# A change to a kernel

A Trainium2 kernel in raw Bass. Each change is traced through the code before it is run; then its result is given, and at the end why.

## The kernel

This version passes the check below. Parts that the changes do not touch are left out, as marked.

~~~python
from contextlib import ExitStack
import concourse.bass as bass
from concourse import mybir
P = 128
ALU = mybir.AluOpType
ACT = mybir.ActivationFunctionType
AX = mybir.AxisListType
F32 = mybir.dt.float32
BF16 = mybir.dt.bfloat16
I32 = mybir.dt.int32
U32 = mybir.dt.uint32
class Steps:
# ... lines 13 to 42 left out
def wait(eng, sem, value):
    if not (isinstance(value, int) and value <= 0):
        eng.wait_ge(sem, value)
# ... lines 46 to 123 left out
def norm_and_project(nc, x_dram, xn_dram, mask_dram, kbias_dram, w, shared, load_ahead, x_space, qs_dram, ks_dram, vs_dram, ffn_dram, B, T, C, HEADS,
# ... lines 125 to 130 left out
    CH = TT * P
    NT = B * T // P
    HT = NT // B
    N = B * T // CH
    NB = N // B
    D = C // HEADS
    E = w["Wr"].shape[1]
# ... lines 138 to 539 left out
def attention(nc, qs_dram, ks_dram, vs_dram, kbias_dram, mask_dram, att_dram, slots_dram, x_dram, xn_dram, ffn_dram, gamma, x1_dram,
# ... lines 541 to 644 left out
    TT, NCH, NQB = 4, KT // 4, NQ // B
# ... lines 646 to 670 left out
    rows_in = sem("c_rows_in")
# ... lines 672 to 687 left out
    with nc.Block() as block:
        @block.sync
        def _(sp):
# ... lines 691 to 705 left out
            def rows(m, qb):
# ... lines 707 to 710 left out
                for hh in range(HQ):
                    sp.dma_start(qa[rest_at[hh]:rest_at[hh] + 3, m % 2, hh, qb * QB:(qb + 1) * QB].rearrange("c (t n) -> c t n", n=P),
                                 mT[12 * hh:12 * hh + 12, :]).then_inc(rows_in, 16)
# ... lines 714 to 796 left out
        def _(pe):
# ... lines 798 to 811 left out
            for kind, n, a, hh in steps:
# ... lines 813 to 829 left out
                elif kind == "score":
# ... lines 831 to 833 left out
                    if hh == 0 and (a == 0 or groups[a - 1][0] != qb):
                        pe.wait_ge(rows_in, (n * NB + qb + 1) * 64)
# ... lines 836 to 877 left out
        def _(dve):
# ... lines 879 to 949 left out
            for j, (kind, n, a, hh) in enumerate(steps):
# ... lines 951 to 986 left out
                elif kind == "rows":
                    dve.wait_ge(mturn_ok, n * NB + a + 1)
                    wait(dve, rows_in, (n * NB + a) * 64)
# ... lines 990 to 1008 left out
def join_and_project(nc, x_dram, xn_dram, att_dram, ffn_dram, gamma, x1_dram, rows_dram, turned_dram, wqkv, router_w, ahead, QT, KT,
# ... lines 1010 to 1014 left out
    CH = TT * P
    NCH = T // CH
# ... lines 1017 to 1028 left out
    NR, E = prob.shape[1], prob.shape[2]
# ... lines 1030 to 1037 left out
    pl = ps("e_pl", [P, NR, E])
# ... lines 1039 to 1056 left out
    N = B * NCH
# ... lines 1058 to 1275 left out
def landmarks_and_kernel3(nc, QL, KL, KS, KTb, Vb, VTb, qbd, KT, V1, tbd, second_e3t, e_bias, comb, rank, picked, ends, ahead, place, share, GR, TOPG, TOPK, SCALE, T, M, D, NPR, ctx):
# ... lines 1277 to 1302 left out
    NR, E = comb.shape[1], comb.shape[2]
    EG = E // GR
    eb = sb("r_eb", [P, E])
    sc = sb("r_sc", [P, NR, E])
    tmp = sb("r_tmp", [P, 2, NR, E])
    gs = sb("r_gs", [P, NR, GR])
    s1 = sb("r_s1", [P, NR])
# ... lines 1310 to 1312 left out
    keep = sb("r_keep", [P, E, NR])
    fours = sb("r_fours", [P, NR], I32)
    steps_ = sb("r_steps", [P, NR])
    one_e = sb("r_one_e", [P, E])
    total, until = (sb(f"r_{n}", [P, E, NR]) for n in ("total", "until"))
    full, start = (sb(f"r_{n}", [P, E]) for n in ("full", "start"))
    by = sb("r_by", [P, NR, E])
    placef = sb("r_placef", [P, NR])
# ... lines 1321 to 1338 left out
    with nc.Block() as block:
# ... lines 1340 to 1343 left out
        def _(pool):
# ... lines 1345 to 1371 left out
            step(nc.gpsimd.iota(fours[:], pattern=[[P, NR]], base=0, channel_multiplier=0))
# ... lines 1373 to 1494 left out
        def _(dve):
# ... lines 1496 to 1510 left out
            def group_scores():
                dve.wait_ge(r_in, 16)
                both(tt, sc[:], comb[:], eb[:].unsqueeze(1).to_broadcast([P, NR, E]), ALU.add)
# ... lines 1514 to 1525 left out
            def count(val, n, items):
                for i0 in items:
                    for after in (True, False):
# ... lines 1529 to 1533 left out
                        for l, i, cols in part:
                            me = val[:, :, i:i + 1].to_broadcast([P, NR, cols.stop - cols.start])
# ... lines 1536 to 1541 left out
            def choose_groups():
# ... lines 1543 to 1545 left out
                both(tt, groups, groups, rank[:, 1, :, 0:GR].unsqueeze(3).to_broadcast([P, NR, GR, EG]), ALU.mult)
# ... lines 1547 to 1575 left out
            def count_tiles():
                both(tt, total[:], until[:, :, NR - 1:NR].to_broadcast([P, E, NR]),
                     steps_[:].unsqueeze(1).to_broadcast([P, E, NR]), ALU.is_gt)
                both(nc.vector.tensor_reduce, full[:], total[:], AX.X, ALU.add)
                both(nc.vector.tensor_tensor_scan, ends[:], one_e[:], full[:], 0.0, ALU.mult, ALU.add)
                both(tt, start[:], ends[:], full[:], ALU.subtract)
                both(ts, start[:], start[:], float(P), None, ALU.mult)
                both(tt, ahead[:], ahead[:], over(start[:], NR), ALU.add)
            def of_choice(dst, val, k):
                both(nc.vector.scalar_tensor_tensor, by[:], rank[:, 0], float(k), val, ALU.is_equal, ALU.mult)
                both(nc.vector.tensor_reduce, dst, by[:], AX.X, ALU.add)
            def find_places(k):
                of_choice(placef[:], ahead[:].rearrange("p e t -> p t e"), k)
                both(nc.vector.tensor_copy, place[:, k], placef[:])
            def route(n, bm, r):
                if n == 0:
                    group_scores()
                elif n == 1:
                    choose_groups()
                elif n < 2 + E // 2:
                    count(sc[:], E, [2 * (n - 2)])
                elif n == 2 + E // 2:
                    pick()
                elif n == 3 + E // 2:
                    weights()
                elif n == COUNT:
                    count_ahead()
                elif n == COUNT + 1:
                    count_tiles()
                elif n == COUNT + 2:
                    find_places(0)
                elif n == COUNT + 3:
                    of_choice(share[:, 0], comb[:], 0)
                    lanes.join(0)
            def shift_marks(n, bm, r):
                if n == 0:
                    dve.wait_ge(s2_ok, 1)
                    mark_step(nc.vector.tensor_reduce(mx[:], marks, AX.X, ALU.max))
                    tt(d2[:], marks, over(mx[:], M), ALU.subtract).then_inc(d_ok, 1)
            def normalise_marks(n, bm, r):
                if n == 0:
                    dve.wait_ge(e_ok, 1)
                    mark_step(nc.vector.tensor_reduce(sm[:], e2[:], AX.X, ALU.add))
                    mark_step(nc.vector.reciprocal(sm[:], sm[:]))
                    tt(e2[:], e2[:], over(sm[:], M), ALU.mult).then_inc(k2_ok, 1)
                elif n == 1:
                    dve.wait_ge(cs_ok, 1)
                    mark_step(nc.vector.tensor_reduce(cm[:], marks, AX.X, ALU.max))
                    nc.vector.reciprocal(cm[:], cm[:]).then_inc(cm_ok, 1)
            def maximum(n, bm, r):
                s = r % 2
                for h in range(2):
                    wait(dve, s3_ok, n * 2 + (h + 1))
                    nc.vector.tensor_reduce(nmh[:, s, h:h + 1], p3[:, h * HT:(h + 1) * HT], AX.X, ALU.max,
                                            negate=True).then_inc(mh_ok, 1)
                wait(dve, ex_ok, n * 2 - 2)
                wait(dve, mh_ok, n * 2 + 2)
                nc.vector.tensor_tensor(nmx[:, s:s + 1], nmh[:, s, 0:1], nmh[:, s, 1:2], ALU.min).then_inc(mx_ok, 1)
            def take_values(n, bm, r):
                wait(dve, u_ok, n + 1)
                wait(dve, w_ok, n)
                nc.vector.tensor_copy(ttb[:], pu[:]).then_inc(uc_ok, 1)
            def divide(n, bm, r):
                s = r % 2
                if n == 0:
                    dve.wait_ge(c_ok, 1)
                wait(dve, ex_ok, n * 2 + 2)
                nc.vector.tensor_tensor(rs[:, s:s + 1], sums[:, r, 0:1], sums[:, r, 1:2], ALU.add).then_inc(rs_ok, 1)
                wait(dve, rs_ok, n * 2 + 1)
                nc.vector.reciprocal(rs[:, s:s + 1], rs[:, s:s + 1]).then_inc(rs_ok, 1)
                wait(dve, rs_ok, n * 2 + 2)
                wait(dve, w_ok, n + 1)
                nc.vector.tensor_scalar(tsc[:], pw[:, 0:32], rs[:, s:s + 1], None, ALU.mult).then_inc(ts_ok, 1)
                wait(dve, ts_ok, n + 1)
                dst = tbd[:, bass.ds(n, 1), :][:, 0]
                nc.vector.tensor_tensor(dst.rearrange("p (h d) -> p h d", h=2), tsc[:].rearrange("p (h d) -> p h d", h=2),
                                        over(bmask[:], 16), ALU.mult).then_inc(o_ok, 1)
            staggered(dve, NPR, DEPTH, [(2, take_counts), (2, normalise_marks), (1, maximum), (1, shift_marks), (4, divide), (3, take_values), (2, route)], 4)
def scatter(nc, dst, index, src):
    return nc.gpsimd.indirect_dma_start(out=dst, out_offset=bass.IndirectOffsetOnAxis(ap=index.bitcast(U32), axis=0), in_=src,
                                        in_offset=None)
def inverse(nc, KTb, Vb, VTb, tbd, W, comb, rank, ends, ahead, place, share, owner, rows_dram, xrows, slots_dram, early, TOPK, NPR, ITERS,
            ctx):
    sb = lambda name, shape, dt=F32: ctx.enter_context(nc.sbuf_tensor(name, shape, dt))
# ... lines 1660 to 1665 stand in the diff
    eye = sb("i_eye", [P, M])
    eyes = sb("i_eyes", [P, 3, M])
    NR, E = comb.shape[1], comb.shape[2]
    NT = owner.shape[1]
    C = xrows.shape[2] - 16
    chain = sem("r_chain2")
    tiles_i = sb("r_tiles_i", [1, NT], I32)
    tiles_f = sb("r_tiles_f", [1, NT])
    by = sb("r_by2", [P, NR, E])
    placef = sb("r_placef2", [P, NR])
    before = sb("r_before", [1, NT, E])
    ownerf = sb("r_ownerf", [1, NT])
    consts, share_ok, tag_ok, sent = (sem(f"r_{n}") for n in ("consts2", "share_ok", "tag_ok", "sent"))
    chain_p = sem("r_chain_p")
    pm = ps("i_pm", [P, 2 * NG, 4 * P])
    pq = pm[:, :, 0:4 * M].rearrange("p b (k m) -> p b k m", m=M)
    id0, eye_ok, mm_ok, dv_ok, ac_ok, w_ok = (
        sem(f"i_{n}") for n in ("id0", "eye_ok", "mm_ok", "dv_ok", "ac_ok", "w_ok"))
    rows_in = [sem(f"r_rows_in{i}") for i in range(2)]
    with nc.Block() as block:
        @block.sync
        def _(sp):
            for i, part in enumerate((slice(0, NR // 4), slice(NR // 4, NR))):
                sp.dma_start(xrows[:, part, 0:C], rows_dram.rearrange("(n p) c -> p n c", p=P)[:, part]).then_inc(rows_in[i], 16)
        @block.gpsimd
        def _(pool):
            nc.gpsimd.memset(eye[:], 0.0).then_inc(id0, 1)
            for h in range(2):
                pool.wait_ge(id0, h + 1)
                nc.gpsimd.affine_select(out=eye[:], in_=eye[:], compare_op=ALU.not_equal, fill=1.0, base=-h * M,
                                        pattern=[[-1, M]], channel_multiplier=1).then_inc(id0, 1)
            pool.wait_ge(id0, 3)
            for i, v in enumerate((7.0, 15.0, 13.0)):
                nc.gpsimd.tensor_scalar(eyes[:, i, :], eye[:], v, None, ALU.mult).then_inc(eye_ok, 1)
            step = Steps(pool, chain_p)
            step(nc.gpsimd.iota(tiles_i[:], pattern=[[1, NT]], base=0, channel_multiplier=0))
            nc.gpsimd.tensor_copy(tiles_f[:], tiles_i[:]).then_inc(consts, 1)
            nc.gpsimd.memset(xrows[:, :, C:], 0.0).then_inc(tag_ok, 1)
            pool.wait_ge(tag_ok, 1)
            for k in range(-(-early // NR)):
                if k:
                    pool.wait_ge(sent, 16 * k * NR)
                nc.gpsimd.iota(xrows[:].bitcast(I32)[:, :, C:C + 1], pattern=[[P * TOPK, NR], [1, 1]], base=k,
                               channel_multiplier=TOPK).then_inc(tag_ok, 1)
                wait(pool, share_ok, k)
# ... lines 1711 to 1716 stand in the diff
            pool.wait_ge(sent, 16 * early)
        @block.tensor
        def _(pe):
            def iteration(it):
                plan = ((KTb, Vb), (Vb, KTb), (At, X), (At, X), (VTb, B3), (B3, VTb))
                for i, (lhs, rhs) in enumerate(plan):
                    for g in range(NG):
                        dv = {0: 0, 1: 0, 2: 1, 3: 2, 4: 3, 5: 3}[i]
                        ac = {0: 0, 1: 0, 2: 1, 3: 1, 4: 1, 5: 1}[i]
                        if dv == 0:
                            wait(pe, dv_ok, it * (3 * NG))
                            wait(pe, ac_ok, it * (3 * NG))
                        else:
                            pe.wait_ge(dv_ok, it * (3 * NG) + ((dv - 1) * NG + g + 1))
                            pe.wait_ge(ac_ok, it * (3 * NG) + ((ac - 1) * NG + g + 1))
                        if i == 5:
                            pe.wait_ge(dv_ok, it * (3 * NG) + (2 * NG + g + 1))
                        for k in range(4):
                            n = g * 4 + k
                            for h in two:
                                mm = nc.tensor.matmul(pq[h, (i % 2) * NG + g, k, :], lhs[h, n, :], rhs[h, n, :],
                                                      start=True, stop=True, tile_position=(h.start, h.start))
                        mm.then_inc(mm_ok, 1)
            for it in range(ITERS):
                iteration(it)
            pe.wait_ge(ac_ok, ITERS * 3 * NG)
            pe.wait_ge(dv_ok, ITERS * 3 * NG)
            for n in range(NPR):
                for h in two:
                    mm = nc.tensor.matmul(pm[h, 0, n * 32:(n + 1) * 32], VTb[h, n, :], tbd[h, n, :], start=True, stop=True,
                                          tile_position=(h.start, h.start))
            mm.then_inc(w_ok, 1)
        @block.scalar
        def _(act):
            for it in range(ITERS):
                for i, dst, scale in ((1, At, 1.0), (4, Vb, 0.25), (5, VTb, 0.25)):
                    for g in range(NG):
                        act.wait_ge(mm_ok, it * (6 * NG) + (i * NG + g + 1))
                        nc.scalar.activation(dst[:, g * 4:g * 4 + 4, :], pq[:, (i % 2) * NG + g], ACT.Copy,
                                             scale=scale).then_inc(ac_ok, 1)
            act.wait_ge(w_ok, 1)
            nc.scalar.copy(W[:].rearrange("p n e -> p (n e)"), pm[:, 0]).then_inc(ac_ok, 1)
            act.wait_ge(ac_ok, ITERS * 3 * NG + 1)
        @block.vector
        def _(dve):
            dve.wait_ge(eye_ok, 3)
            lanes = Lanes(dve, chain, 2)
            tt, ts = nc.vector.tensor_tensor, nc.vector.tensor_scalar
            def both(operation, *operands):
                lanes.join(1)
                lanes(0, operation, *operands)
                lanes.last[1] = lanes.last[0]
            def of_choice(dst, val, k):
                both(nc.vector.scalar_tensor_tensor, by[:], rank[:, 0], float(k), val, ALU.is_equal, ALU.mult)
                both(nc.vector.tensor_reduce, dst, by[:], AX.X, ALU.add)
            def find_place_and_share(k):
                of_choice(placef[:], ahead[:].rearrange("p e t -> p t e"), k)
                both(nc.vector.tensor_copy, place[:, k], placef[:])
                of_choice(share[:, k], comb[:], k)
                lanes.join(0)
                dve.sem_inc(share_ok, 1)
            def compare_owners():
                dve.wait_ge(consts, 1)
                both(tt, before[:], ends[0:1, :].unsqueeze(1).to_broadcast([1, NT, E]), over(tiles_f[:], E), ALU.is_le)
            def find_owners():
                both(nc.vector.tensor_reduce, ownerf[:], before[:], AX.X, ALU.add)
                both(ts, ownerf[:], ownerf[:], float(E - 1), None, ALU.min)
                both(nc.vector.tensor_copy, owner[:], ownerf[:])
                lanes.join(0)
            def polynomial(it, i, dst, e):
                for g in range(NG):
                    dve.wait_ge(mm_ok, it * (6 * NG) + (i * NG + g + 1))
                    nc.vector.scalar_tensor_tensor(dst[:, g * 4:g * 4 + 4, :], pq[:, (i % 2) * NG + g], -1.0,
                                                   eyes[:, e:e + 1, :].to_broadcast([P, 4, M]), ALU.mult,
                                                   ALU.add).then_inc(dv_ok, 1)
            for it in range(ITERS):
                for i, dst, e in ((0, X, 0), (2, X, 1), (3, B3, 2)):
                    polynomial(it, i, dst, e)
                if it + 1 < TOPK:
                    find_place_and_share(it + 1)
                elif it + 1 == TOPK:
                    compare_owners()
                elif it == TOPK:
                    find_owners()
def kernel1(nc, QT, KS, W, wproj, x1_dram, load_ahead, place, share, xrows, slots_dram, early, B, T, C, M, D, ctx):
# ... lines 1802 to 1808 left out
    N, DEPTH = B * NT, 8
# ... lines 1810 to 1826 left out
    tag_ok, sent = sem("k_tag_ok"), sem("k_sent")
    TOPK, NR = place.shape[1], place.shape[2]
# ... lines 1829 to 1832 left out
    with nc.Block() as block:
# ... lines 1834 to 1842 left out
        def _(pool):
# ... lines 1844 to 1850 left out
            per = -(-(TOPK * NR - early) // N)
            def send(n, u, s):
                for i in range(early + n * per, min(early + n * per + per, TOPK * NR)):
                    k, t = i // NR, i % NR
                    if t == 0:
                        wait(pool, sent, 16 * (i - early))
                        nc.gpsimd.iota(xrows[:].bitcast(I32)[:, :, C:C + 1], pattern=[[P * TOPK, NR], [1, 1]], base=k,
                                       channel_multiplier=TOPK).then_inc(tag_ok, 1)
                        nc.gpsimd.tensor_copy(xrows[:, :, C + 1:C + 2], share[:, k].unsqueeze(2)).then_inc(tag_ok, 1)
                        pool.wait_ge(tag_ok, 2 * (k - early // NR + (early % NR == 0)))
                    scatter(nc, slots_dram, place[:, k, t:t + 1], xrows[:, t, :]).then_inc(sent, 16)
# ... lines 1862 to 1866 left out
            wait(pool, sent, 16 * (TOPK * NR - early))
# ... lines 1868 to 1956 left out
def experts(nc, turned_dram, gu, d, w_in, owner, y4_space, x2, slots_dram, parts_dram, out_dram, N, C, I, E, NSH,
# ... lines 1958 to 1960 left out
    K, CH, TT = C // P, 512, 4
    NCH, NR = N // CH, N // P
# ... lines 1963 to 1981 left out
    py = ps[:, 4:8].rearrange("p (s b) (t c) -> p s (b t) c", s=2, c=C)
# ... lines 1983 to 2152 left out
                    nc.vector.tensor_copy(hT[:, m % 2], phT[:, m % 2]).then_inc(ht_ok, 1)
                m = n - 3
                if 0 <= m < NU:
                    dve.wait_ge(yp_ok, m + 1)
                    if m >= YB:
                        dve.wait_ge(back[m % YB], 32 * (m // YB))
                    dve.wait_ge(kept, m + 1)
                    tt(yr[:, m % YB], pyr[:, m % 2], tags[:, 2 * m:2 * m + 2, 1:2].to_broadcast([P, 2, C]), ALU.mult).then_inc(yr_ok, 1)
            step = Steps(dve, summed)
            def gate(q):
                dve.wait_ge(s_ok, q + 1)
                dve.wait_ge(u_ok, q + 1)
                if q >= 2:
                    dve.wait_ge(y_ok, 2 * (q - 1))
                tt(sh[:, q % 2], pg[:, q % 2, 1, :], ssg[:, q % 2], ALU.mult).then_inc(h_ok, 1)
            def add_routed(c, ranks):
                s = c % 2
                if ranks[0] == 0:
                    dve.wait_ge(y4_in[s], 16 * (c // 2 + 1))
                for k in ranks:
                    step(tt(result(c), result(c), by_half(y4[:, s, :, k * C:(k + 1) * C]), ALU.add))
            def add_shared(c):
                for h in range(2):
                    dve.wait_ge(y_ok, 2 * (NSH * (c + 1) - 1) + h + 1)
                    tt(result(c, h), result(c, h), by_half(py[:, c % 2, h * TH:(h + 1) * TH]), ALU.add).then_inc(o_ok, 1)
            for q in range(NQ + 1):
                if q < NQ:
                    gate(q)
                if q >= 1:
                    c, e = divmod(q - 1, NSH)
                    if e == 0:
                        add_routed(c, (0, 1))
                    else:
                        add_routed(c, (2, 3))
                        add_shared(c)
def two_layers(nc, x, Wq, bq, Wk, bk, Wv, bv, gamma, beta, Wr, br, W1, b1, W2, b2, w_qkv, w_proj, router_wT, e_bias,
               gate_w, up_w, down_w, sh_gate_w, sh_up_w, sh_down_w, out):
    B, T, C = x.shape
    N = B * T
    HEADS, HV = 16, 32
    DA = C // HEADS
    NQ = B * HEADS // 4
    NPR = B * HEADS // 2
    M, ITERS = 64, 6
    E, GROUPS, TOP_GROUPS, TOP_K, SCALE = 16, 4, 2, 4, 2.5
    I = gate_w.shape[2]
    NSH = sh_gate_w.shape[1]
    flat = lambda a: a.rearrange("b t c -> (b t) c")
    dram = lambda name, shape, dt=F32: nc.dram_tensor(name, shape, dt).ap()
    xn = dram("s_xn", [N, C])
    mask = dram("s_mask", [P, N // P])
    kbias = dram("s_kbias", [B * HEADS, T], BF16)
    qs = dram("s_qs", [2, B * C, 3, T], BF16)
    ks = dram("s_ks", [2, B * C, 3, T], BF16)
    vs = dram("s_vs", [NQ, P, T // P, 4, HV])
    ffn = dram("s_ffn", [N, C])
    att = dram("s_att", [P, NQ, T // P, 4 * DA])
    x1 = dram("s_x1", [N, C])
    XW = C + 16
    NSLOT = -(-(N * TOP_K + E * (P - 1)) // P // 8) * 8
    rows_dram = dram("s_rows", [N, C])
    turned = dram("s_turned", [N // 512, P, C // P, 512])
    slots = dram("s_slots", [NSLOT * P, XW])
    parts = dram("s_parts", [N * TOP_K + NSLOT * P, C])
    w = dict(Wq=Wq, Wk=Wk, Wv=Wv, bq=bq, bk=bk, bv=bv, Wr=Wr, br=br, W1=W1, b1=b1, W2=W2, b2=b2)
    rows = lambda a: a.rearrange("f c s t -> f (c s) t")
    with ExitStack() as kept:
        QT = kept.enter_context(nc.sbuf_tensor("QT", [P, B * C // P, T], F32))
        ahead_r, ahead = (QT[:, i * C // P:(i + 1) * C // P].rearrange("p k t -> p (k t)").rearrange("p (n t c) -> p n t c", t=4, c=C)
                          for i in range(2))
        with nc.cleanup_on_exit():
            with ExitStack() as first:
                shared, load = first_weights(nc, w, beta, C, Wr.shape[1], first)
                with ExitStack() as c:
                    norm_and_project(nc, flat(x), xn, mask, kbias, w, shared, load, QT, qs, ks, vs, ffn, B, T, C, HEADS, HV, c)
            with ExitStack() as c:
                attention(nc, rows(qs), rows(ks), vs, kbias, mask, att, slots, flat(x), xn, ffn, gamma, x1, ahead, ahead_r,
                          B, T, C, HEADS, HV, c)
        with nc.cleanup_on_exit():
            with ExitStack() as layer:
# ... lines 2233 to 2239 stand in the diff
                    W = sb("W", [P, NPR, 32])
                    xrows = sb("x_rows", [P, N // P, XW])
                    KT = xrows[:].rearrange("p n c -> p (n c)")[:, 0:B * C // P * T].rearrange("p (a t) -> p a t", t=T)
                    with ExitStack() as k23:
                        s2 = lambda name, shape: k23.enter_context(nc.sbuf_tensor(name, shape, F32))
                        comb = s2("comb", [P, N // P, E])
                        rank = s2("r_rank", [P, 2, N // P, E])
                        ends = s2("r_ends", [P, E])
                        slots_ahead = s2("r_ahead", [P, E, N // P])
                        picked = k23.enter_context(nc.sbuf_tensor("r_picked", [P, N // P, E], BF16))
                        tbd = s2("tbd", [P, NPR, 32])
                        k2T, inv, invT = (s2(n, [P, NPR, P]) for n in ("k2T", "inv", "invT"))
                        unused = [a[:].rearrange("p n c -> p (n c)")[:, NPR * M:].rearrange("p (t c) -> p t c", c=P) for a in (k2T, inv)]
                        stacked = [a[:].rearrange("p n c -> p (n c)")[:, 0:NPR * M].rearrange("p (n m) -> p n m", m=M) for a in (k2T, inv, invT)]
                        with ExitStack() as kv:
                            s3 = lambda name, shape: kv.enter_context(nc.sbuf_tensor(name, shape, F32))
                            V1 = s3("V1", [P, B, NPR // B, T // P, 32])
                            QL, KL = (s3(n, [P, B * C // P, M]) for n in ("QL", "KL"))
                            qbd = s3("qbd", [P, NPR, P])
                            with ExitStack() as c:
                                join_and_project(nc, flat(x), xn, att, ffn, gamma, x1, rows_dram, turned, w_qkv, router_wT, ahead, QT, KT, V1,
                                                 QL, KL, comb, (k2T, inv, invT, qbd), B, T, C, M, c)
                            with ExitStack() as c:
                                landmarks_and_kernel3(nc, QL, KL, KS, *stacked, qbd, KT, V1[:].rearrange("p b q t e -> p (b q) t e"), tbd, unused, e_bias, comb, rank, picked, ends, slots_ahead, place, share, GROUPS,
                                        TOP_GROUPS, TOP_K, SCALE, T, M, DA, NPR, c)
                        with ExitStack() as c:
                            inverse(nc, *stacked, tbd, W, comb, rank, ends, slots_ahead, place, share, owner, rows_dram, xrows, slots, EARLY, TOP_K, NPR, ITERS, c)
                    gu, d, w_in, load = expert_weights(nc, gate_w, up_w, down_w, sh_gate_w, sh_up_w, sh_down_w, C, I, E, NSH, lm)
                    with ExitStack() as c:
                        kernel1(nc, QT, KS, W, w_proj, x1, load, place, share, xrows, slots, EARLY, B, T, C, M, DA, c)
                    with ExitStack() as c:
                        experts(nc, turned, gu, d, w_in, owner, xrows, QT, slots, parts, flat(out), N, C, I, E, NSH, TOP_K, c)
_INS = ['L0_attn_x', 'L0_attn_Wq', 'L0_attn_bq', 'L0_attn_Wk', 'L0_attn_bk', 'L0_attn_Wv', 'L0_attn_bv',
        'L0_attn_gamma', 'L0_attn_beta', 'L0_ffn_Wr', 'L0_ffn_br', 'L0_ffn_W1', 'L0_ffn_b1', 'L0_ffn_W2', 'L0_ffn_b2',
        'L1_attn_w_qkv', 'L1_attn_w_proj', 'L1_ffn_router_weight', 'L1_ffn_e_bias', 'L1_ffn_gate_w', 'L1_ffn_up_w',
        'L1_ffn_down_w', 'L1_ffn_sh_gate_w', 'L1_ffn_sh_up_w', 'L1_ffn_sh_down_w']
def kernel(**inputs):
    import numpy as _np
    import concourse.bacc as _bacc
    from concourse import mybir as _mybir
    from concourse.bass_utils import run_bass_kernel_spmd as _run
    a = {n: _np.asarray(inputs[n]) for n in _INS}
    C = a['L0_attn_x'].shape[2]
    I = a['L1_ffn_gate_w'].shape[1]
    a['L1_ffn_router_weight'] = a['L1_ffn_router_weight'].T
    for n in ('gate', 'up'):
        a[f'L1_ffn_{n}_w'] = a[f'L1_ffn_{n}_w'].transpose(2, 0, 1)
        a[f'L1_ffn_sh_{n}_w'] = a[f'L1_ffn_sh_{n}_w'].T.reshape(C, -1, I)
    a['L1_ffn_down_w'] = a['L1_ffn_down_w'].transpose(2, 0, 1)
    a['L1_ffn_sh_down_w'] = a['L1_ffn_sh_down_w'].reshape(C, -1, I).transpose(2, 1, 0)
    nc = _bacc.Bacc("TRN2", target_bir_lowering=False, num_devices=1)
    arrays, args = {}, []
    for name in _INS:
        v = _np.ascontiguousarray(a[name])
        arrays[f"in_{name}_dram"] = v
        args.append(nc.dram_tensor(f"in_{name}_dram", v.shape, _mybir.dt.from_np(v.dtype), kind="ExternalInput").ap())
    shape = a['L0_attn_x'].shape
    args.append(nc.dram_tensor("out_0_dram", shape, _mybir.dt.float32, kind="ExternalOutput").ap())
    two_layers(nc, *args)
    r = _run(nc, [arrays], core_ids=[0])
    return r.results[0]["out_0_dram"]
~~~

## The check

Each version is built for the chip and then run in the instruction-level simulator with its race detector on. The run must end, and the outputs must be finite and agree with the reference within bounds. A version can fail by a data race, a semaphore race, a deadlock, NaN or inf, wrong values, a read of memory that it has not written, or a refusal by the build. The simulator fills memory that was never written with NaN and refuses most reads of bytes that still belong to an earlier tile. The race detector takes semaphore waits and drains, with what follows from them, as order. Queue order serves between TensorE's matmuls and transposes, except in the row-tile case below; on another engine it does not order a compute instruction's write after an earlier compute instruction's read, whatever the distance. It also counts as data races, when nothing orders them, two engines on one PSUM bank and 32-partition quadrant, reads included; two matmuls from different row tiles of one tiling mode into one bank and quadrant; and two Pool instructions in which different Q7 cores both read or both write the same 16 partitions, the cores being counted from each operand's start partition. A wait on an engine's compute instruction covers its earlier compute instructions. Most reads of SBUF or PSUM bytes last written under another tensor's name are refused, padding included.

## Change 1, to the kernel above

~~~diff
--- before.py
+++ after.py
@@ -1660,6 +1660,7 @@
     ps = lambda name, shape, dt=F32: ctx.enter_context(nc.psum_tensor(name, shape, dt))
     sem = lambda name: nc.alloc_semaphore(name=name)
     NG, M = NPR // 4, VTb.shape[2]
+    SPACING = 6
     two = [slice(h * M, (h + 1) * M) for h in range(2)]
     At, X = (sb(f"i_{n}", [P, NPR, M]) for n in ("At", "X"))
     B3 = sb("i_B3", [P, NPR, M])
@@ -1711,6 +1712,7 @@
                 nc.gpsimd.tensor_copy(xrows[:, :, C + 1:C + 2], share[:, k].unsqueeze(2)).then_inc(tag_ok, 1)
                 pool.wait_ge(tag_ok, 2 * k + 3)
                 for t in range(min(NR, early - k * NR)):
+                    wait(pool, mm_ok, (k * NR + t) * SPACING)
                     if k == 0 and t in (0, NR // 4):
                         pool.wait_ge(rows_in[t // (NR // 4)], 16)
                     scatter(nc, slots_dram, place[:, k, t:t + 1], xrows[:, t, :]).then_inc(sent, 16)
@@ -2233,7 +2235,7 @@
                 place = layer.enter_context(nc.sbuf_tensor("place", [P, TOP_K, N // P], I32))
                 share = layer.enter_context(nc.sbuf_tensor("share", [P, TOP_K, N // P], F32))
                 owner = layer.enter_context(nc.sbuf_tensor("owner", [1, NSLOT], I32))
-                EARLY = 64
+                EARLY = 48
                 with ExitStack() as lm:
                     sb = lambda name, shape: lm.enter_context(nc.sbuf_tensor(name, shape, F32))
                     KS = sb("KS", [P, B * C // P, M])
~~~

### Trace

1. Hunks in order.
   - `SPACING = 6` in `inverse`: a Python constant, with no memory attached.
   - `wait(pool, mm_ok, (k * NR + t) * SPACING)`: a new wait on the Pool queue ahead of each scatter, on `mm_ok`, which until now only ScalarE and VectorE waited on.
   - `EARLY = 64` becomes 48: trip counts of the scatter loops in `inverse` and in `kernel1`, plus the values waited for on `sent` and `tag_ok`.

2. Sizes. `NPR = B * HEADS // 2` is 8B. `pm = ps("i_pm", [P, 2 * NG, 4 * P])` takes one 2 KiB bank (512 fp32) per middle index, and PSUM has 8 banks per partition, so 2·NG ≤ 8. `nc.scalar.copy(W[:]..., pm[:, 0])` copies 512 columns into NPR·32 columns, so NPR = 16, B = 2 and NG = 4. `ITERS` is 6. T is not printed, so NR = N/P is kept symbolic, with 16 and 32 as trial values.

3. Is the new operand legal? `mm_ok` is allocated with the `i_` semaphores before the `nc.Block()`. The helper `wait` skips values ≤ 0, so index 0 issues no wait. A second engine waiting on a rising semaphore changes no value, and only TensorE increments it, in program order. Nothing clears it inside the printed block. No semaphore race comes from this line.

4. How high does `mm_ok` rise? `mm.then_inc(mm_ok, 1)` stands at the level of the `for g` body, after the k and h loops, so it fires once per (i, g). One iteration has 6 plan entries × 4 groups = 24 increments. After it=0 the value is 24, after it=2 it is 72, after it=5 it is 144. The later matmuls into `pm[h, 0, ...]` end with `mm.then_inc(w_ok, 1)`, which is another semaphore. The last ScalarE wait, 5·24 + 5·4 + 3 + 1 = 144, agrees with that maximum.

5. What does Pool ask for? The loops `for k in range(-(-early // NR))` and `for t in range(min(NR, early - k * NR))` give k·NR + t every value from 0 to early − 1 = 47, whatever NR is.
   - Index 0: no wait. Index 1: 6. Index 2: 12.
   - Index 24: 144, met exactly by the last group of it=5.
   - Index 25: 150, above 144.
   - Index 47: 282.

   With NR = 16, index 25 is k=1, t=9; with NR = 32 it is k=0, t=25. Both lie inside the loop.

6. Can anything supply the missing 6 increments? The four engine bodies of `inverse` are printed in full. None but TensorE's increments `mm_ok`. TensorE finishes its block regardless of Pool, as its waits are on `dv_ok` and `ac_ok` only. Pool therefore stays at a wait for 150, and the block never joins.

7. Does an earlier wait stop or fail first? For k ≥ 1, `pool.wait_ge(sent, 16 * k * NR)` counts exactly the scatters issued so far. `wait(pool, share_ok, k)` is met by `find_place_and_share(it + 1)` at it = k − 1. `tag_ok` starts at 1 and gains 2 per k, so `2 * k + 3` is exact. `place[:, k]` is written before the `share_ok` increment, after `lanes.join(0)`. Indices 0 to 24 run as before, only later.

8. `kernel1` with 48, for completeness. With NR = 16, i = 48 gives k=3, t=0: `sent` needs 0, then iota and copy bring `tag_ok` to 2, and the wait is 2·(3 − 3 + 1) = 2. With NR = 32, i = 48 is k=1, t=16, whose tags the k=1 pass of `inverse` left in `xrows`; i = 64 waits for `sent` 256, which is 16 scatters, and `tag_ok` 2·(2 − 1 + 0) = 2. Both work out, and the closing wait 16·(TOPK·NR − 48) matches the scatters, provided the left-out calls run every `send`. This code is never reached, however.

9. No operand, shape or allocation grows, so the build has nothing new to object to on space. Reads and writes of `xrows` keep their existing waits, so the added wait opens no race.

10. Weighing: one fault, certain on every schedule. The scatter at index 25 waits for `mm_ok` ≥ 150 while the semaphore ends at 144. The forecast is a hang in `inverse`, before any later stage can show an effect.

Verdict before the run: it deadlocks (chance of passing: 2 in 100).

### Result

The version deadlocked.

~~~text
DeadlockException: Deadlock detected!
simulate(): machine quiescent with 5 timeline(s) still parked — deadlock:
  Core 0: PL is stuck at I-18550 (RegisterMove, just before kernel.py:1655): i_mm_ok (Sem187) is 144 and must be >= 150. Everything found on this core that adds to it has run; PE I-20095 (Matmult, kernel.py:1739) is the last in program order.
  Core 0: ACT is stuck at I-20495 (EventSemaphore, just before kernel.py:1916): barrier_Pool_Activation_PE_DVE_SP_release (Sem97) is 0 and must be >= 1. PL I-20504 (EventSemaphore, just before kernel.py:20) would add 4, but comes 52 instructions after I-18550, where PL is stuck; 3 more instructions would add to it.
  Core 0: SP is stuck at I-20501 (EventSemaphore, just before kernel.py:1838): barrier_Pool_Activation_PE_DVE_SP_release (Sem97) is 0 and must be >= 1. PL I-20504 (EventSemaphore, just before kernel.py:20) would add 4, but comes 52 instructions after I-18550, where PL is stuck; 3 more instructions would add to it.
  Core 0: DVE is stuck at I-20499 (EventSemaphore, just before kernel.py:1926): barrier_Pool_Activation_PE_DVE_SP_release (Sem97) is 0 and must be >= 1. PL I-20504 (EventSemaphore, just before kernel.py:20) would add 4, but comes 52 instructions after I-18550, where PL is stuck; 3 more instructions would add to it.
  ... the rest is left out
~~~

## Trying a fix

Steps 4 to 6 of the trace found this fault: PL's `i_mm_ok` value 144 is TensorE's final count, and its 150 is 25 · 6, index 25 under `SPACING = 6`. The repair must keep 47 · `SPACING` within 144, so 3 fits.

~~~diff
--- before.py
+++ after.py
@@ -1661,5 +1661,5 @@
     sem = lambda name: nc.alloc_semaphore(name=name)
     NG, M = NPR // 4, VTb.shape[2]
-    SPACING = 6
+    SPACING = 3
     two = [slice(h * M, (h + 1) * M) for h in range(2)]
     At, X = (sb(f"i_{n}", [P, NPR, M]) for n in ("At", "X"))
~~~

The last paced index, 47, now waits for 141 of 144 increments, and every earlier one for less. TensorE waits on nothing that the scatters supply, so no cycle arises. No memory is added. The remaining risk is `kernel1` with `EARLY = 48`, which the hang kept from running: its printed `sent` and `tag_ok` counts work out for NR of 16 or 32, but its left-out callers of `send` cannot be checked. Chance of passing: 92 in 100.

The patched version passed the check.

The pass confirms that 141 of 144 is reachable and that `kernel1` runs with `EARLY = 48`; it was not run on a chip. The patch cures the hang and keeps a pace for scatters 1 to 47 (index 0 never waited), giving up the spacing of 6. "The repair must keep 47 · `SPACING` within 144" is too strong: with `EARLY = 25`, or the waited value capped at the final count, 6 could stay as far as this wait goes (neither was run).

## Why change 1 failed

The rule is the arithmetic of the code: a wait for more than the highest count that a semaphore can reach never ends. Before the change the scatter loop of `inverse` waited only on `rows_in`, `share_ok`, `tag_ok` and `sent`, whose counts match the code that raises them, and no wait on the Pool queue there named `mm_ok`; the queue depended on it only through `share_ok`, which VectorE raises after waits on `mm_ok` that are met.

A chip would hang too (not run): the Trainium skill's page on debugging hangs names unsatisfiable semaphore waits as a cause.

The trace in hindsight. The forecast was right, and steps 4 and 5 decided it. Step 2 derived NG = 4 from the copy of 512 columns into `W`, and the final count in the message confirms it. Step 5 did not need the left-out NR, since k·NR + t covers 0 to 47 for any NR. Step 6 is wrong in two details: `inverse` has five engine bodies, the `sync` one included, and TensorE does not finish regardless of Pool, because VectorE, which raises `dv_ok`, waits for `eye_ok` and `consts` from Pool. Pool raises both before its scatter loop, and the `sync` body raises only `rows_in`, so the step's conclusion stands. Step 8 rested on trial values of NR and on the left-out calls of `send`. The failing run stopped before `kernel1`; the patched version ran it with `EARLY = 48` and passed, which bears out the step's conclusion without showing which NR applies.

To carry over. When a wait on another engine's progress semaphore is scaled by a loop index, compute the largest value asked for over the loop and compare it with the highest count that the semaphore can reach.
